# A change to a kernel

A Trainium2 kernel in raw Bass. Each change is traced through the code before it is run; then its result is given, and at the end why.

## The inputs

From the reference program:

~~~python
kernel_name = 'mk_decoder_preln_d4_seqx_r8_42da43'
~~~

The reference program's inputs, by name, type and shape:

~~~text
x: float32 [128, 64, 128]
ctx_1024: float32 [128, 64, 128]
mask_Bx1xSxS2_bf0: bool [128, 1, 64, 64]
L0_attn_Wq: float32 [128, 128]
L0_attn_Wk: float32 [128, 128]
L0_attn_Wv: float32 [128, 128]
L0_attn_Wo: float32 [128, 128]
L0_attn_bo: float32 [128]
L0_attn_Aq: float32 [16, 128]
L0_attn_Bq: float32 [128, 16]
L0_attn_Ak: float32 [16, 128]
L0_attn_Bk: float32 [128, 16]
L0_attn_Av: float32 [16, 128]
L0_attn_Bv: float32 [128, 16]
L0_attn_Ao: float32 [16, 128]
L0_attn_Bo: float32 [128, 16]
L0_xattn_w_q: float32 [128, 128]
L0_xattn_b_q: float32 [128]
L0_xattn_w_k: float32 [128, 128]
L0_xattn_b_k: float32 [128]
L0_xattn_w_v: float32 [128, 128]
L0_xattn_b_v: float32 [128]
L0_xattn_w_o: float32 [128, 128]
L0_xattn_b_o: float32 [128]
L0_ffn_gate_weight: float32 [64, 128]
L0_ffn_e_bias: float32 [64]
L0_ffn_w1: float32 [64, 64, 128]
L0_ffn_w2: float32 [64, 128, 64]
L0_ffn_w3: float32 [64, 64, 128]
L0_ffn_shared_gate: float32 [128, 128]
L0_ffn_shared_up: float32 [128, 128]
L0_ffn_shared_down: float32 [128, 128]
L1_attn_qkv_w: float32 [384, 128]
L1_attn_qkv_b: float32 [384]
L1_attn_proj_w: float32 [128, 128]
L1_attn_proj_b: float32 [128]
L1_attn_rel_pos_emb: float32 [255, 128]
L1_xattn_Wq: float32 [128, 128]
L1_xattn_bq: float32 [128]
L1_xattn_Wk: float32 [128, 128]
L1_xattn_bk: float32 [128]
L1_xattn_Wv: float32 [128, 128]
L1_xattn_bv: float32 [128]
L1_xattn_gamma: float32 [128]
L1_xattn_beta: float32 [128]
L1_ffn_w_gate: float32 [512, 128]
L1_ffn_w_up: float32 [512, 128]
L1_ffn_w_down: float32 [128, 512]
L2_attn_wq: float32 [128, 128]
L2_attn_wk: float32 [32, 128]
L2_attn_wv: float32 [32, 128]
L2_attn_wo: float32 [128, 128]
L2_xattn_wq: float32 [128, 128]
L2_xattn_wk: float32 [128, 128]
L2_xattn_wv: float32 [128, 128]
L2_xattn_wo: float32 [128, 128]
L2_xattn_bo: float32 [128]
L2_ffn_gate_w: float32 [16, 128]
L2_ffn_up_w: float32 [16, 512, 128]
L2_ffn_up_b: float32 [16, 512]
L2_ffn_gw: float32 [16, 512, 128]
L2_ffn_gb: float32 [16, 512]
L2_ffn_down_w: float32 [16, 128, 512]
L2_ffn_down_b: float32 [16, 128]
L2_ffn_sh_gate_w: float32 [256, 128]
L2_ffn_sh_up_w: float32 [256, 128]
L2_ffn_sh_down_w: float32 [128, 256]
L3_attn_Wq: float32 [128, 128]
L3_attn_bq: float32 [128]
L3_attn_Wk: float32 [8, 128]
L3_attn_Wv: float32 [8, 128]
L3_attn_bv: float32 [8]
L3_attn_Wo: float32 [128, 128]
L3_attn_bo: float32 [128]
L3_xattn_wq_w: float32 [128, 128]
L3_xattn_wq_b: float32 [128]
L3_xattn_wk_w: float32 [128, 128]
L3_xattn_wk_b: float32 [128]
L3_xattn_wv_w: float32 [128, 128]
L3_xattn_wv_b: float32 [128]
L3_xattn_wo_w: float32 [128, 128]
L3_xattn_wo_b: float32 [128]
L3_xattn_ln_g: float32 [128]
L3_xattn_ln_b: float32 [128]
L3_ffn_Wq: float32 [128, 128]
L3_ffn_Wk: float32 [128, 128]
L3_ffn_Wv: float32 [128, 128]
L3_ffn_Wo: float32 [128, 128]
L3_ffn_g1: float32 [128]
L3_ffn_b1: float32 [128]
L3_ffn_g2: float32 [128]
L3_ffn_b2: float32 [128]
L3_ffn_Wg: float32 [128, 8]
L3_ffn_W1: float32 [8, 128, 64]
L3_ffn_W2: float32 [8, 64, 128]
~~~

## The kernel

This version passes the check below. Parts that the changes do not touch are left out, as marked.

~~~python
from contextlib import ExitStack, contextmanager
import numpy as np
import concourse.bass as bass
from concourse import mybir
F32 = mybir.dt.float32
U8 = mybir.dt.uint8
U32 = mybir.dt.uint32
I32 = mybir.dt.int32
BF16 = mybir.dt.bfloat16
ALU = mybir.AluOpType
ACT = mybir.ActivationFunctionType
AX = mybir.AxisListType
P = 128
D = 128
S = 64
B = 128
T = B * S
TILES = T // P
QUADS = TILES // 4
QW = 4 * P
HEADS = 16
HD = D // HEADS
GROUPS = 4
GH = HEADS // GROUPS
EPS = 1e-5
MASKED = -1e9
LOWEST = -3e38
# ... lines 28 to 35 left out
QUERY_BIAS = {"L0_xattn", "L1_attn", "L1_xattn", "L3_attn", "L3_xattn"}
KEY_BIAS = {"L0_xattn", "L1_attn", "L1_xattn", "L3_xattn"}
# ... lines 38 to 204 left out
def tile_pipeline(eng, step, depth, count=TILES, unroll=2):
    lead = -(-depth // unroll) * unroll
    rounds = count // unroll
    for it in range(lead):
# ... lines 209 to 212 left out
    for it in range(unroll * rounds, count + depth - 1):
        step(it, it % unroll, count)
def ends_free(it, par):
    return it - par + 2
def active(it, back, ends):
# ... lines 218 to 224 stand in the diff
             "kblock_done", "qblock_done", "first_rows", "s2_psum", "exp_done", "v_done", "o_psum", "on_done"]
    if name in CROSS:
        names += ["ctx_loaded", "loads_passed"]
    if name != "L1_xattn":
        names += ["oT_done", "y_read"]
    if name != "L3_xattn":
        names += ["low_rows", "s1_psum", "mT_done", "max_raw", "max_rest", "max_done", "inv_done"]
# ... lines 232 to 239 left out
    if name == "L3_xattn":
        names += ["mask_done"]
    if name == "L3_ffn":
        names += ["pre_mv_part", "pre_mv_done", "pre_var_done", "pre_rstd_done", "pre_held"]
# ... lines 244 to 254 stand in the diff
    return max(0, min(count, it - back + 1))
X_LOADS = 8
class Part:
    def __init__(self, name, did, tile):
        self.name, self.did, self.tile = name, did, tile
        self.a = ATTENTIONS.index(name)
        self.softmax = name != "L3_xattn"
        self.projects = name != "L1_xattn"
        self.cross = name in CROSS
        self.added = name in MASK_ROWS or name == "L1_attn"
    def columns(self):
        return bass.ds(self.tile * P, P)
class Chain:
    def __init__(self, names):
        self.names, self.steady, self.total = names, None, TILES * len(names)
    def semaphores(self, k, new):
        self.yv_psum, self.front_psum = new("yv_psum"), new("front_psum")
        self.did = [{signal: new(f"{signal}_{name}") for signal in signals(name)} for name in self.names]
# ... lines 273 to 276 left out
    def part(self, it, back):
        s = self.stage(it, back)
        return None if s is None else Part(self.names[s], self.did[s], it - back - TILES * s)
    def name(self, it, back):
        if self.steady is not None:
# ... lines 282 to 288 stand in the diff
        return None, None
# ... lines 290 to 297 left out
        part = self.part(it, back)
        return part if part is not None and part.name == "L3_ffn" else None
    def paired(self, it):
        start, (post, back) = self.part(it, 0), self.normed(it, 0)
        return start is not None and post is not None and start.name == post.name == "L1_xattn"
# ... lines 303 to 309 stand in the diff
            lead = depth or max(depth_of(n) for n in self.names[max(0, s - 1):s + 1])
            first = -(-(TILES * s + lead) // NB)
            ahead = PRENORM if "L3_ffn" in self.names[s:s + 2] else 0
            last = (TILES * (s + 1) - ahead) // NB
            for it in range(at, NB * first):
                step(it, it % NB)
            self.steady = s
            with eng.Fori(first, last) as group:
                for u in range(NB):
                    step(NB * group + u, u)
            self.steady = None
            at = NB * last
        for it in range(at, self.total + (depth or depth_of(self.names[-1])) - 1):
            step(it, it % NB)
def after(eng, c, signal, it, back, each=1):
    if c.steady is None and it < back:
        return
    s = c.steady if c.steady is not None else min(len(c.names) - 1, (it - back) // TILES)
    if signal in c.did[s]:
        count = it - back - TILES * s + 1
        last = TILES + post_back("L1_xattn") if c.names[s] == "L1_xattn" and signal in MOMENTS else TILES
        eng.wait_ge(c.did[s][signal], each * (count if c.steady is not None else min(last, count)))
MOMENTS = ("mv_done", "var_done", "rstd_done", "nmr_done")
def moment(name, signal, it, back, later=0):
# ... lines 334 to 338 left out
def scores_read(c, it, back):
    return "guard_done" if c.name(it, back) == "L1_xattn" else "exp_done"
def head_pos(g, h):
    return (g % 2) * 512 + (g // 2) * GH * S + h * S
def attention_loads(k, sp, c):
    def stage_loads(s, name):
        did, first = c.did[s], TILES * s
        def passed(sem, value):
            if positive(value):
                sp.wait_ge(sem, value)
                sp.sem_inc(did["loads_passed"], 1)
# ... lines 350 to 376 stand in the diff
            stage_loads(s, name)
def attention_pool(k, pool, c):
    nc = k.nc
    def step(it, par):
        b1, b2, b3 = ((par - back) % NB for back in (1, 2, 3))
        start, norm, keys = c.part(it, 0), c.part(it, 1), c.part(it, 2)
# ... lines 383 to 385 left out
        post, pb = c.normed(it, 0)
        if c.steady is None and it == TILES and c.names[0] == "L0_attn":
            pool.wait_ge(k.loaded_late, k.late_total)
        early = c.prenormed(it, -PRENORM)
# ... lines 390 to 397 left out
        both = c.paired(it)
# ... lines 399 to 408 left out
        if start is not None and not both:
            after(pool, c, "mv_done", it, 0)
            nc.gpsimd.tensor_tensor(k.vareps[:, par, 0:1], k.meanvar[:, par, 1:2], k.eps[:, 0:1],
                                    ALU.add).then_inc(start.did["var_done"], 1)
            after(pool, c, "var_done", it, 0)
            nc.gpsimd.tensor_tensor(k.rstd[:, par, 0:1], k.vareps[:, par, 0:1], k.half_power[:, 0:1],
                                    ALU.pow).then_inc(start.did["rstd_done"], 1)
            after(pool, c, "rstd_done", it, 0)
# ... lines 417 to 423 stand in the diff
            after(pool, c, *moment(post.name, "var_done", it, pb))
            nc.gpsimd.tensor_tensor(k.rstd[:, buf, 1:2], k.vareps[:, buf, 1:2], k.half_power[:, 0:1],
                                    ALU.pow).then_inc(post.did[moment(post.name, "rstd_done", it, pb)[0]], 1)
            after(pool, c, *moment(post.name, "rstd_done", it, pb))
            nc.gpsimd.tensor_tensor(k.nmr[:, buf, 1:2], k.negmean[:, buf, 1:2], k.rstd[:, buf, 1:2],
# ... lines 429 to 435 stand in the diff
            qT = k.qT[:, b2, :].rearrange("p (o n) -> p o n", o=1).broadcast_to([P, GH, P])
            nc.gpsimd.tensor_tensor(k.qblock[:, b2, :, :], qT, masks, ALU.mult).then_inc(keys.did["qblock_done"], 1)
        if guarded is not None:
            after(pool, c, "v_raw", it, 3)
            pool_pause(k, pool, guarded.did["guard_pause"], 6, guarded.tile)
            nc.gpsimd.tensor_scalar(k.v_high[:, :], k.v_sum[:, b3, :], 0.0, None,
                                    ALU.max).then_inc(guarded.did["v_high_done"], 1)
            nc.gpsimd.tensor_scalar(k.v_low[:, :], k.v_sum[:, b3, :], 0.0, None,
# ... lines 444 to 450 stand in the diff
            name, xt = norm.name, stream_of(k, norm.name)[:, norm.columns()]
            after(pool, c, "held_done" if name == "L1_xattn" else "xn_done", it, 1)
            if name in POST_NORM:
                kept = k.held[:, norm.columns()]
                if name == "L3_xattn":
                    nc.gpsimd.tensor_tensor(kept, k.xn[:, b1, :], k.bo[:, norm.a, :],
                                            ALU.add).then_inc(norm.did["held_done"], 1)
# ... lines 458 to 460 left out
                nc.gpsimd.tensor_tensor(xt, xt, k.bo[:, norm.a, :], ALU.add).then_inc(norm.did["bias_done"], 1)
# ... lines 462 to 466 left out
def top_halves(ap):
    return ap.bitcast(BF16)[:, 1::2]
# ... lines 469 to 477 left out
def attention_pe(k, pe, c):
    nc = k.nc
    low, high = (0, 1), (2, 3)
    def weights(part, m):
        return k.attn_w[:, part.a, m, :]
# ... lines 483 to 506 left out
    def key_scores(part, buf, groups, first):
        for g in groups:
            rows = slice(32 * g, 32 * g + 32)
            for b in range(2):
                out, place = keys_at(part, g, b)
                mm = nc.tensor.matmul(
                    out.rearrange("p (h s) -> p h s", h=GH), k.kT[rows, buf, S * b:S * b + S],
                    k.qblock[rows, buf, :, S * b:S * b + S],
                    start=not part.softmax or first, stop=not part.softmax, tile_position=place)
        return mm
    def less_max(part, buf, h, groups):
        for g in groups:
            rows = slice(32 * g, 32 * g + 32)
            for b in range(2):
                out, place = keys_at(part, g, b)
                mm = nc.tensor.matmul(
                    out[:, S * h:S * h + S], k.pick_bf[rows, S * h:S * h + S], k.mT[rows, buf, S * b:S * b + S],
                    start=False, stop=groups == low and h == GH - 1, tile_position=place)
        return mm
    def mix(part, buf, hh):
        for u in range(2):
            h = 8 * u + hh
            at = head_pos(h // GH, h % GH)
            for b in range(2):
                r = 1 - b if part.softmax and u else b
                rows = slice(S * r, S * r + S)
                mm = nc.tensor.matmul(k.ps_o[S * b:S * b + S, u, S * hh:S * hh + S],
                                      k.probT[rows, buf, at:at + S],
# ... lines 535 to 544 stand in the diff
        score1 = score1 if score1 is not None and score1.softmax else None
        less = score2 if score2 is not None and score2.softmax else None
# ... lines 547 to 556 stand in the diff
                nc.tensor.matmul(k.ps_v[:, 0:S], source[:, 0:P], wv[:, 0:S], start=True, stop=True)
                mm = nc.tensor.matmul(k.ps_v[:, S:P], source[:, S:S + P], wv[:, S:P], start=True, stop=True)
# ... lines 559 to 605 stand in the diff
            if score2 is not None and score2.added:
                add_rows(score2, k.s2, 1, bk)
# ... lines 608 to 653 stand in the diff
                                     bias=k.norm_cols[:, 1:2])
                nc.scalar.activation(k.xnT[:, b1, 0:P], k.ps_xT, ACT.Identity, scale=k.norm_cols[:, 0:1],
                                     bias=k.norm_cols[:, 1:2]).then_inc(norm.did["xT_done"], 1)
            else:
                if not norm.cross:
# ... lines 659 to 665 stand in the diff
                nc.scalar.activation(k.qT[:, b2, :], k.ps_q, ACT.Copy)
            if project.name in KEY_BIAS:
                nc.scalar.activation(k.kT[:, b2, :], k.ps_k, ACT.Identity,
                                     bias=k.bqk[:, project.a, 1:2]).then_inc(project.did["kT_done"], 1)
# ... lines 670 to 682 stand in the diff
                nc.scalar.activation(k.held[:, start.columns()], k.x[:, start.columns()], ACT.Identity,
                                     scale=k.rstd[:, par, 0:1], bias=k.nmr[:, par, 0:1]).then_inc(start.did["held_done"], 1)
        post, back = c.normed(it, 1)
# ... lines 686 to 696 stand in the diff
    nc = k.nc
    def post_sums(part, back, it, par):
# ... lines 699 to 705 stand in the diff
        else:
# ... lines 707 to 726 stand in the diff
        nc.vector.bn_stats(k.post_stats[:, par, :], post).then_inc(part.did["post_mv_part"], 1)
        after(dve, c, "mv_part", it, 0)
        nc.vector.memset(k.pause[:, 0:1], 0.0)
        nc.vector.bn_aggr(k.meanvar[:, par, :], k.stats[:, par, :]).then_inc(start.did["mean_done"], 1)
        after(dve, c, "post_mv_part", it, back)
        nc.vector.memset(k.pause[:, 2:3], 0.0)
        nc.vector.bn_aggr(k.post_meanvar[:, par, :], k.post_stats[:, par, :]).then_inc(part.did["post_mean_done"], 1)
        after(dve, c, "mean_done", it, 0)
        after(dve, c, "post_mean_done", it, back)
        nc.vector.tensor_scalar(k.negmean[:, par, :], k.moments[:, par, :, 0], -1.0, None,
                                ALU.mult).then_inc(start.did["mv_done"], 1)
    def post_finish(part, back, it, par):
        buf = (par - back) % NB
        post, xt = k.post[:, buf, :], k.x[:, part.columns()]
        after(dve, c, "post_scaled", it, back)
        nc.vector.tensor_tensor(post, post, k.post_gain[:, 2 * POST_NORM[part.name], :],
                                ALU.mult).then_inc(part.did["post_gained"], 1)
        after(dve, c, "post_gained", it, back)
# ... lines 745 to 755 stand in the diff
        if early is not None:
            buf = (par + PRENORM - 1) % NB
            after(dve, c, "pre_rstd_done", it, 1 - PRENORM)
            nc.vector.tensor_scalar(k.held[:, early.columns()], k.x[:, early.columns()], k.pre[:, buf, 0:1],
                                    k.pre[:, buf, 3:4], ALU.subtract, ALU.mult).then_inc(early.did["pre_held"], 1)
        both = c.paired(it)
        finish, fb = c.normed(it, 2)
        post, pb = c.normed(it, 0)
# ... lines 764 to 767 left out
        if post is not None and not both:
# ... lines 769 to 785 stand in the diff
            dve.wait_ge(k.x_rest, (X_LOADS - 1) * c.loads)
        early = c.prenormed(it, -PRENORM)
        if early is not None:
            buf = (par + PRENORM) % NB
            after(dve, c, "pre_held", it, 0)
            nc.vector.bn_stats(k.pre_stats[:, buf, :], k.x[:, early.columns()]).then_inc(early.did["pre_mv_part"], 1)
            after(dve, c, "pre_mv_part", it, -PRENORM)
            nc.vector.memset(k.pause[:, 2:3], 0.0)
            nc.vector.bn_aggr(k.pre[:, buf, 0:2], k.pre_stats[:, buf, :]).then_inc(early.did["pre_mv_done"], 1)
# ... lines 795 to 801 stand in the diff
                               stream_of(k, start.name)[:, start.columns()]).then_inc(start.did["mv_part"], 1)
            after(dve, c, "mv_part", it, 0)
            nc.vector.memset(k.pause[:, 0:1], 0.0)
            nc.vector.bn_aggr(k.meanvar[:, par, 0:2], k.stats[:, par, :]).then_inc(start.did["mean_done"], 1)
            after(dve, c, "mean_done", it, 0)
# ... lines 807 to 814 stand in the diff
            inv = k.rowinv[:, :].rearrange("p (u h e) -> p u h e", u=2, e=1)
            sums = mixed(k)[:, :, :, HD:HD + 1]
            after(dve, c, "o_psum", it, mb)
            if mixes.name == "L1_xattn":
# ... lines 819 to 825 stand in the diff
            nc.vector.tensor_tensor(k.o[:, (par - mb) % NB, :].rearrange("p (u h d) -> p u h d", u=2, d=HD),
                                    mixed(k)[:, :, :, 0:HD], inv.broadcast_to([P, 2, HEADS // 2, HD]),
                                    ALU.mult).then_inc(mixes.did["on_done"], 1)
        if soft is not None:
# ... lines 830 to 835 left out
            if soft.name == "L1_xattn":
                nc.vector.tensor_scalar(whole, whole, LOWEST / 3, None, ALU.max).then_inc(soft.did["max_guarded"], 1)
                after(dve, c, "max_guarded", it, 3)
            nc.vector.tensor_tensor(max_part(k, b3, 1), whole, top_of(k, b3, 0),
                                    ALU.subtract).then_inc(soft.did["max_rest"], 1)
            after(dve, c, "max_rest", it, 3)
            nc.vector.tensor_tensor(max_part(k, b3, 2), max_part(k, b3, 1), top_of(k, b3, 1),
# ... lines 843 to 854 stand in the diff
def relative_rows(k, sp):
    sp.wait_ge(k.rel_out, 16)
    for row in range(S):
        for bias, first in [(k.relpos, 0), (k.relposT, 2 * P)]:
# ... lines 859 to 862 left out
    for bias in [k.relpos, k.relposT]:
# ... lines 864 to 866 left out
    for bias, c in [(k.relpos, C_FUTURE), (k.relposT, C_FUTURE_T)]:
# ... lines 868 to 878 left out
        self.before, self.length, self.passed = tile * length, length, 0
# ... lines 880 to 1295 left out
        self.NB = blocks
# ... lines 1297 to 1327 left out
def route_pass(k, ps, m, r):
    nc = k.nc
    E = r.E
# ... lines 1331 to 1583 left out
def score_pass(k, ps, m, r):
    nc = k.nc
    E = r.E
# ... lines 1587 to 1691 left out
    chunk, earlier = k.consts[:, C_CHUNK:C_CHUNK + P], k.consts[:, C_EARLIER:C_EARLIER + P]
# ... lines 1693 to 1815 left out
def find_slots(k, ps, r):
    nc = k.nc
    E, NB = r.E, r.NB
# ... lines 1819 to 1827 left out
        after = [k.prob[:, :, :].rearrange("p b n -> p (b n)").bitcast(BF16), wide[:, half * P:2 * half * P]]
        after = [a[:, 0:half * P] for a in after]
# ... lines 1830 to 1834 left out
        after = [k.held[:, :].bitcast(BF16)[:, 0:CW * NB]]
# ... lines 1836 to 1838 left out
    after = [a.rearrange("p (e b t) -> p e b t", b=NB, t=P) for a in after]
# ... lines 1840 to 1948 left out
def small_experts(k, ps, r):
    nc = k.nc
    E, F = r.E, 64
# ... lines 1952 to 2077 left out
def large_experts(k, ps, r):
    nc = k.nc
    H = 512
    NC = 4
    WC = 3 * 512 + 2 * NC + D
# ... lines 2083 to 2094 left out
    with nc.Block() as block:
# ... lines 2096 to 2218 left out
        def _(act):
            def step(it, u, ends):
                par = u % 2
                if active(it, 2, ends):
# ... lines 2223 to 2228 left out
                    for c in range(NC):
# ... lines 2230 to 2232 left out
                        nc.scalar.activation(gate[:, c % 2, :], ps[:, c % 2, :], ACT.Silu,
                                             bias=w[:, wb, 1536 + c:1536 + c + 1]).then_inc(k.g_silu, 1)
# ... lines 2235 to 2264 left out
def build(nc, d, stages):
    k = Kernel()
    k.nc, k.d, k.phases, k.x_loads = nc, d, 0, 0
    with ExitStack() as ctx:
        def sb(name, shape, dt=F32):
            return ctx.enter_context(nc.sbuf_tensor(name, shape, dt))
# ... lines 2271 to 2273 left out
        k.held = sb("held", [P, TILES * D])
        k.consts = sb("consts", [P, C_END])
        k.attn_w = sb("attn_w", [P, NA, 4, D])
        k.bqk = sb("bqk", [P, NA, 2])
# ... lines 2278 to 2285 left out
        k.rstd = sb("rstd", [P, NB, 2])
        k.negmean = sb("negmean", [P, NB, 2])
        k.eps = sb("eps", [P, 1])
        k.nmr = sb("nmr", [P, NB, 2])
        k.half_power = sb("half_power", [P, 1])
        k.pause = sb("pause", [P, 8])
        k.xn = sb("xn", [P, NB, D])
        k.xnT = sb("xnT", [P, NB, P + S])
        k.qT = sb("qT", [P, NB, P])
        k.kT = sb("kT", [P, NB, P])
        k.kblock = sb("kblock", [P, NB, GH, P])
        k.v9 = sb("v9", [P, NB, HEADS * (HD + 1) + S])
        k.rowmax = sb("rowmax", [P, NB, P])
        k.mT = sb("mT", [P, NB, P], BF16)
# ... lines 2300 to 2302 left out
        k.probT = sb("probT", [P, NB, HEADS * S])
        k.rowinv = sb("rowinv", [P, HEADS])
        k.o = sb("o", [P, NB, D])
        k.oT = sb("oT", [P, NB, P])
        k.post = sb("post", [P, NB, D])
# ... lines 2308 to 2311 left out
        k.z_dram = nc.dram_tensor("z_dram", (T, D), F32, kind="Internal").ap()
        k.pre_stats = sb("pre_stats", [P, NB, 6])
        k.pre = sb("pre", [P, NB, 4])
        k.post_stats = sb("post_stats", [P, NB, 6])
        k.post_meanvar = k.moments[:, :, 1, :]
# ... lines 2317 to 2319 left out
        k.maskadd = sb("maskadd", [P, NB, S])
# ... lines 2321 to 2324 left out
        k.ident_bf = sb("ident_bf", [P, P], BF16)
# ... lines 2326 to 2364 left out
        k.bits = sb("bits", [P, 3 * QUADS], I32)
# ... lines 2366 to 2382 stand in the diff
        k.r_gmask = sb("r_gmask", [P, 32])
# ... lines 2384 to 2396 left out
        k.row_le = k.probT[:, 2, :].rearrange("p (b u t) -> p b u t", b=2, u=4)
        k.c_thr = sb("c_thr", [P, 2, 1])
        k.c_count = sb("c_count", [P, 8])
# ... lines 2400 to 2406 stand in the diff
        k.g_gidx = sb("g_gidx", [P, 2, 4], U32)
        k.g_sidx = sb("g_sidx", [P, 2, 4], U32)
        k.g_wcol = sb("g_wcol", [P, 2, 4])
        def dram(name, shape):
            return nc.dram_tensor(name, shape, F32, kind="Internal").ap()
        k.x_dram = dram("x_dram", (T + P, D))
        k.cum_dram = dram("cum_dram", (64 * TILES, P))
# ... lines 2414 to 2424 stand in the diff
        k.s2 = ps[:, 2:4, :]
        k.ps_o = ps[:, 4:6, :]
        k.ps_q = ps[:, 6, 0:128]
        k.ps_k = ps[:, 6, 128:256]
        k.ps_mT = ps[:, 6, 256:384]
        k.ps_xT = ps[:, 6, 384:512]
        k.ps_y = ps[:, 7, 0:128]
        k.ps_v = ps[:, 7, 128:256]
        k.ps_oT = ps[:, 7, 256:384]
# ... lines 2434 to 2574 left out
def lay_out(i):
    z = np.zeros((D,), np.float32)
    zz = np.zeros((D, D), np.float32)
    qkv, b3 = i["L1_attn_qkv_w"], i["L1_attn_qkv_b"]
    def rep(w, times):
        return np.repeat(w.reshape(-1, HD, *w.shape[1:]), times, axis=0).reshape(-1, *w.shape[1:])
    weights = [
# ... lines 2582 to 2648 left out
~~~

## The check

Each version is built for the chip and then run in the instruction-level simulator with its race detector on. The run must end, and the outputs must be finite and agree with the reference within bounds. A version can fail by a data race, a semaphore race, a deadlock, NaN or inf, wrong values, a read of memory that it has not written, or a refusal by the build. The simulator fills memory that was never written with NaN and refuses most reads of bytes that still belong to an earlier tile.

## Change 1, to the kernel above

~~~diff
--- before.py
+++ after.py
@@ -218,7 +218,7 @@
     return ends is None or 0 <= it - back < ends
 def positive(value):
     return not isinstance(value, int) or value > 0
-NB = 3
+NB = 4
 CHAINS = [["L0_attn", "L0_xattn"], ["L1_attn", "L1_xattn"], ["L2_attn", "L2_xattn"], ["L3_attn", "L3_xattn", "L3_ffn"]]
 def signals(name):
     names = ["mv_part", "mean_done", "mv_done", "var_done", "rstd_done", "nmr_done", "xn_done", "kT_done", "xT_done",
@@ -244,11 +244,11 @@
     return names
 PRENORM = 2
 def depth_of(name):
-    return {"L1_xattn": 12, "L3_xattn": 10}.get(name, 8)
+    return {"L1_xattn": 13, "L3_xattn": 11}.get(name, 9)
 def mix_back(name):
-    return 6 if name == "L1_xattn" else 5
+    return 7 if name == "L1_xattn" else 6
 def post_back(name):
-    return {"L1_xattn": 9, "L3_xattn": 7}[name]
+    return {"L1_xattn": 10, "L3_xattn": 8}[name]
 def upto(it, back, ends, count=TILES):
     if ends is None:
         return it - back + 1
@@ -282,7 +282,7 @@
             return self.names[self.steady]
         return self.names[max(0, min(len(self.names) - 1, (it - back) // TILES))]
     def mixing(self, it):
-        for back in (5, 6):
+        for back in (6, 7):
             part = self.part(it, back)
             if part is not None and mix_back(part.name) == back:
                 return part, back
@@ -303,7 +303,7 @@
     def fronts(self, it):
         if self.steady is not None:
             return it
-        return min(self.total + (1 if self.names[-1] == "L3_xattn" else 3), it)
+        return min(self.total + (1 if self.names[-1] == "L3_xattn" else 4), it)
     def run(self, eng, step, depth=None):
         at = 0
         for s, name in enumerate(self.names):
@@ -350,27 +350,27 @@
         def step(it, par, ends):
             par += first
             if active(it, 1, ends):
-                passed(c.yv_psum, first + it - 3)
+                passed(c.yv_psum, first + it - NB)
                 passed(did["ctx_loaded"], 32 * upto(it - 1, 1, ends))
                 buf = (par - 1) % NB
                 sp.dma_start(k.ctxT[:, buf, 0:P],
                              k.d["ctxT"][:, bass.ds((it - 1) * P, P)]).then_inc(did["ctx_loaded"], 16)
                 sp.dma_start(k.ctxT[:, buf, P:P + S],
                              k.d["ctxT"][:, bass.ds((it - 1) * P, S)]).then_inc(did["ctx_loaded"], 16)
-            if name == "L1_xattn" and active(it, 7, ends):
-                passed(did["z_stored"], 32 * upto(it - 1, 7, ends))
-                passed(did["on_done"], upto(it, 7, ends))
+            if name == "L1_xattn" and active(it, 8, ends):
+                passed(did["z_stored"], 32 * upto(it - 1, 8, ends))
+                passed(did["on_done"], upto(it, 8, ends))
                 for b in range(2):
-                    sp.dma_start(k.z_dram[bass.ds((it - 7) * P + S * b, S), :]
+                    sp.dma_start(k.z_dram[bass.ds((it - 8) * P + S * b, S), :]
                                   .rearrange("s c -> (s c)").rearrange("(h q d) -> q h d", h=HEADS, d=HD),
-                                 k.o[S * b:S * b + S, (par - 7) % NB, :].rearrange("p (h d) -> p h d", d=HD)
+                                 k.o[S * b:S * b + S, (par - 8) % NB, :].rearrange("p (h d) -> p h d", d=HD)
                                  ).then_inc(did["z_stored"], 16)
-            if name == "L1_xattn" and active(it, 8, ends):
-                passed(did["z_loaded"], 16 * upto(it - 1, 8, ends))
-                passed(did["z_stored"], 32 * upto(it, 8, ends))
-                passed(did["post_sum"], upto(it, 11, ends))
-                sp.dma_start(k.z[:, (par - 8) % NB, :],
-                             k.z_dram[bass.ds((it - 8) * P, P), :]).then_inc(did["z_loaded"], 16)
+            if name == "L1_xattn" and active(it, 9, ends):
+                passed(did["z_loaded"], 16 * upto(it - 1, 9, ends))
+                passed(did["z_stored"], 32 * upto(it, 9, ends))
+                passed(did["post_sum"], upto(it, 9 + NB, ends))
+                sp.dma_start(k.z[:, (par - 9) % NB, :],
+                             k.z_dram[bass.ds((it - 9) * P, P), :]).then_inc(did["z_loaded"], 16)
         tile_pipeline(sp, step, depth_of(name), unroll=NB)
     for s, name in enumerate(c.names):
         if name in CROSS:
@@ -417,7 +417,7 @@
             nc.gpsimd.tensor_tensor(k.nmr[:, par, 0:1], k.negmean[:, par, 0:1], k.rstd[:, par, 0:1],
                                     ALU.mult).then_inc(start.did["nmr_done"], 1)
         if post is not None and not both:
-            buf = (par - pb) % NB
+            buf = par
             after(pool, c, *moment(post.name, "mv_done", it, pb))
             nc.gpsimd.tensor_tensor(k.vareps[:, buf, 1:2], k.post_meanvar[:, buf, 1:2], k.eps[:, 0:1],
                                     ALU.add).then_inc(post.did[moment(post.name, "var_done", it, pb)[0]], 1)
@@ -429,7 +429,7 @@
                                     ALU.mult).then_inc(post.did[moment(post.name, "nmr_done", it, pb)[0]], 1)
         if keys is not None:
             after(pool, c, "kT_done", it, 2)
-            after(pool, c, "s2_psum", it, 5)
+            after(pool, c, "s2_psum", it, 2 + NB)
             kT = k.kT[:, b2, :].rearrange("p (o n) -> p o n", o=1).broadcast_to([P, GH, P])
             masks = k.key_scale[:, keys.a, :].rearrange("p (h o) -> p h o", o=1).broadcast_to([P, GH, P])
             nc.gpsimd.tensor_tensor(k.kblock[:, b2, :, :], kT, masks, ALU.mult).then_inc(keys.did["kblock_done"], 1)
@@ -444,7 +444,7 @@
                                     ALU.min).then_inc(guarded.did["v_low_done"], 1)
             after(pool, c, "v_high_done", it, 3)
             after(pool, c, "v_low_done", it, 3)
-            after(pool, c, "o_psum", it, 6)
+            after(pool, c, "o_psum", it, 3 + NB)
             nc.gpsimd.tensor_tensor(values(k, b3), heads_of(k.v_low[:, :]), heads_of(k.v_high[:, :]),
                                     ALU.add).then_inc(guarded.did["v_done"], 1)
         if norm is not None:
@@ -535,10 +535,22 @@
                                       k.v9[rows, buf, (HD + 1) * h:(HD + 1) * h + S],
                                       start=True, stop=True, tile_position=(S * r, S * b))
         return mm
+    def values_mixable(mixes, it, mb):
+        if mixes is not None:
+            after(pe, c, "exp_done", it, mb)
+            after(pe, c, "v_done", it, mb)
+            after(pe, c, "on_done", it, mb + 1)
+    def scores_writable(score1, score2, it):
+        if score1 is not None:
+            after(pe, c, "max_done", it, 4)
+            after(pe, c, "kblock_done", it, 3)
+        if score2 is not None:
+            after(pe, c, scores_read(c, it, 6), it, 6)
+            after(pe, c, "qblock_done", it, 5)
     def step(it, par):
-        b1, b2, b3, b4, b5, b6, b7 = ((par - back) % NB for back in (1, 2, 3, 4, 5, 6, 7))
-        norm, project, score1, score2 = c.part(it, 1), c.part(it, 2), c.part(it, 3), c.part(it, 4)
-        value, turn, out = score1, c.part(it, 6), c.part(it, 7)
+        b1, b2, b3, b5, b7, b8 = ((par - back) % NB for back in (1, 2, 3, 5, 7, 8))
+        norm, project, score1, score2 = c.part(it, 1), c.part(it, 2), c.part(it, 3), c.part(it, 5)
+        value, turn, out = score1, c.part(it, 7), c.part(it, 8)
         turn = turn if turn is not None and turn.projects else None
         out = out if out is not None and out.projects else None
         mixes, mb = c.mixing(it)
@@ -547,10 +559,10 @@
         mm = None
         if value is not None or turn is not None or out is not None:
             after(pe, c, values_read(c, it, 4), it, 4)
-            after(pe, c, "y_read", it, 8)
-            after(pe, c, "oT_done", it, 7)
+            after(pe, c, "y_read", it, 9)
+            after(pe, c, "oT_done", it, 8)
         if out is not None:
-            mm = nc.tensor.matmul(k.ps_y, k.oT[:, b7, :], weights(out, 3), start=True, stop=True)
+            mm = nc.tensor.matmul(k.ps_y, k.oT[:, b8, :], weights(out, 3), start=True, stop=True)
         if value is not None:
             source, wv = k.ctxT[:, b3, :] if value.cross else k.xnT[:, b3, :], weights(value, 2)
             if value.softmax:
@@ -559,47 +571,42 @@
             else:
                 mm = nc.tensor.matmul(k.ps_v, source[:, 0:P], wv, start=True, stop=True)
         if turn is not None:
-            after(pe, c, "on_done", it, 6)
-            mm = nc.tensor.transpose(k.ps_oT, k.o[:, b6, :], k.ident)
+            after(pe, c, "on_done", it, 7)
+            mm = nc.tensor.transpose(k.ps_oT, k.o[:, b7, :], k.ident)
         if mm is not None:
             mm.then_inc(c.yv_psum, 1)
         mm = None
         after(pe, c, "kT_done", it, 3)
         if c.steady is None:
             after(pe, c, "xT_done", it, 2)
-            after(pe, c, "mT_done", it, 5)
+            after(pe, c, "mT_done", it, 6)
         if project is not None:
             if project.cross:
                 after(pe, c, "ctx_loaded", it, 2, each=32)
             nc.tensor.matmul(k.ps_q, weights(project, 0), k.xnT[:, b2, 0:P], start=True, stop=True)
             mm = nc.tensor.matmul(k.ps_k, weights(project, 1),
                                   k.ctxT[:, b2, 0:P] if project.cross else k.xnT[:, b2, 0:P], start=True, stop=True)
-        if mixes is not None:
-            after(pe, c, "exp_done", it, mb)
-            after(pe, c, "v_done", it, mb)
-            if not mixes.projects or not mixes.softmax:
-                after(pe, c, "on_done", it, mb + 1)
-        if score2 is not None:
-            after(pe, c, scores_read(c, it, 5), it, 5)
-        if score1 is not None:
-            after(pe, c, "max_done", it, 4)
-            after(pe, c, "kblock_done", it, 3)
-        if score2 is not None and (score1 is None or score1.did is not score2.did):
-            after(pe, c, "kblock_done", it, 4)
-        if score2 is not None:
-            after(pe, c, "qblock_done", it, 4)
+        early = less is None or any(part is not None and part.added for part in (score1, score2))
+        if less is None:
+            values_mixable(mixes, it, mb)
+            scores_writable(score1, score2, it)
         if norm is not None:
             after(pe, c, "xn_done", it, 1)
             mm = nc.tensor.transpose(k.ps_xT, k.xn[:, b1, :], k.ident)
         if less is not None:
-            after(pe, c, "max_done", it, 4)
-            mm = nc.tensor.matmul(k.ps_mT, top_halves(k.rowmax[:, b4, :]), k.ident_bf[:, :], start=True, stop=True)
+            values_mixable(mixes, it, mb)
+            if early:
+                scores_writable(score1, score2, it)
+            after(pe, c, "max_done", it, 5)
+            mm = nc.tensor.matmul(k.ps_mT, top_halves(k.rowmax[:, b5, :]), k.ident_bf[:, :], start=True, stop=True)
         if mm is not None:
             mm.then_inc(c.front_psum, 1)
         if mixes is not None:
             for hh in range(HEADS // 2):
                 mm = mix(mixes, (par - mb) % NB, hh)
             mm.then_inc(mixes.did["o_psum"], 1)
+        if not early:
+            scores_writable(score1, score2, it)
         for bk in range(2):
             if score1 is not None and score1.added:
                 add_rows(score1, k.s1, 0, bk)
@@ -608,46 +615,46 @@
         if score1 is not None:
             query_scores(score1, b3, low).then_inc(score1.did["low_rows"], 1)
         if score2 is not None:
-            mm = key_scores(score2, b4, high, first=not score2.added)
+            mm = key_scores(score2, b5, high, first=not score2.added)
             if less is not None:
-                after(pe, c, "mT_done", it, 4)
+                after(pe, c, "mT_done", it, 5)
                 for h in range(GH):
-                    mm = less_max(less, b4, h, high)
+                    mm = less_max(less, b5, h, high)
             mm.then_inc(score2.did["first_rows"], 1)
         if score1 is not None:
             after(pe, c, "low_rows", it, 3)
             query_scores(score1, b3, high).then_inc(score1.did["s1_psum"], 1)
         if score2 is not None:
-            after(pe, c, "first_rows", it, 4)
-            mm = key_scores(score2, b4, low, first=False)
+            after(pe, c, "first_rows", it, 5)
+            mm = key_scores(score2, b5, low, first=False)
             if less is not None:
                 for h in range(GH):
-                    mm = less_max(less, b4, h, low)
+                    mm = less_max(less, b5, h, low)
             mm.then_inc(score2.did["s2_psum"], 1)
-    c.run(pe, step, depth=8)
+    c.run(pe, step, depth=9)
 def attention_act(k, act, c):
     nc = k.nc
     def step(it, par):
-        b1, b2, b3, b4, b5, b6 = ((par - back) % NB for back in (1, 2, 3, 4, 5, 6))
-        start, norm, project, value, soft, plain, turn = (c.part(it, back) for back in range(7))
+        b1, b2, b3, b5, b6, b7 = ((par - back) % NB for back in (1, 2, 3, 5, 6, 7))
+        start, norm, project, value, soft, plain, turn = (c.part(it, back) for back in (0, 1, 2, 3, 5, 6, 7))
         turn = turn if turn is not None and turn.projects else None
         soft = soft if soft is not None and soft.softmax else None
         plain = plain if plain is not None and plain.name == "L3_xattn" else None
         if turn is not None:
             act.wait_ge(c.yv_psum, it - 2)
-            after(act, c, "y_read", it, 7)
+            after(act, c, "y_read", it, 8)
             if c.name(it, 3) in VALUE_BIAS:
                 after(act, c, values_read(c, it, 3), it, 3)
-            nc.scalar.activation(k.oT[:, b6, :], k.ps_oT, ACT.Copy).then_inc(turn.did["oT_done"], 1)
+            nc.scalar.activation(k.oT[:, b7, :], k.ps_oT, ACT.Copy).then_inc(turn.did["oT_done"], 1)
         if value is not None and value.name not in VALUE_BIAS:
             act.wait_ge(c.yv_psum, it - 2)
-            after(act, c, "y_read", it, 7)
-            after(act, c, "o_psum", it, 6)
+            after(act, c, "y_read", it, 8)
+            after(act, c, "o_psum", it, 3 + NB)
             nc.scalar.activation(values(k, b3), heads_of(k.ps_v), ACT.Copy).then_inc(value.did["v_done"], 1)
         if norm is not None or project is not None or soft is not None:
             act.wait_ge(c.front_psum, c.fronts(it))
         if soft is not None:
-            nc.scalar.activation(k.mT[:, b4, :], k.ps_mT, ACT.Copy).then_inc(soft.did["mT_done"], 1)
+            nc.scalar.activation(k.mT[:, b5, :], k.ps_mT, ACT.Copy).then_inc(soft.did["mT_done"], 1)
         if norm is not None:
             if norm.name == "L3_ffn":
                 nc.scalar.activation(k.xnT[:, b1, P:P + S], k.ps_xT[:, 0:S], ACT.Identity, scale=k.norm_cols[:, 0:1],
@@ -659,7 +666,7 @@
                     nc.scalar.activation(k.xnT[:, b1, P:P + S], k.ps_xT[:, 0:S], ACT.Copy)
                 nc.scalar.activation(k.xnT[:, b1, 0:P], k.ps_xT, ACT.Copy).then_inc(norm.did["xT_done"], 1)
         if project is not None:
-            after(act, c, "s2_psum", it, 5)
+            after(act, c, "s2_psum", it, 2 + NB)
             if project.name in QUERY_BIAS:
                 nc.scalar.activation(k.qT[:, b2, :], k.ps_q, ACT.Identity, bias=k.bqk[:, project.a, 0:1])
             else:
@@ -670,13 +677,13 @@
             else:
                 nc.scalar.activation(k.kT[:, b2, :], k.ps_k, ACT.Copy).then_inc(project.did["kT_done"], 1)
         if plain is not None:
-            after(act, c, "o_psum", it, 5)
-            nc.scalar.activation(k.o[:, b5, :].rearrange("p (u h d) -> p u h d", u=2, d=HD),
+            after(act, c, "o_psum", it, 6)
+            nc.scalar.activation(k.o[:, b6, :].rearrange("p (u h d) -> p u h d", u=2, d=HD),
                                  mixed(k)[:, :, :, 0:HD], ACT.Copy).then_inc(plain.did["on_done"], 1)
         if start is not None:
             after(act, c, "nmr_done", it, 0)
-            if c.name(it, 3) == "L3_xattn":
-                after(act, c, "held_done", it, 3)
+            if c.name(it, NB) == "L3_xattn":
+                after(act, c, "held_done", it, NB)
             nc.scalar.activation(k.xn[:, par, :], stream_of(k, start.name)[:, start.columns()], ACT.Identity,
                                  scale=k.rstd[:, par, 0:1], bias=k.nmr[:, par, 0:1]).then_inc(start.did["xn_done"], 1)
             if start.name == "L1_xattn":
@@ -686,11 +693,11 @@
         if post is not None:
             buf = (par - back) % NB
             after(act, c, *moment(post.name, "nmr_done", it, back, 1))
-            nc.scalar.activation(k.post[:, buf, :], k.post[:, buf, :], ACT.Identity, scale=k.rstd[:, buf, 1:2],
-                                 bias=k.nmr[:, buf, 1:2]).then_inc(post.did["post_scaled"], 1)
+            nc.scalar.activation(k.post[:, buf, :], k.post[:, buf, :], ACT.Identity, scale=k.rstd[:, b1, 1:2],
+                                 bias=k.nmr[:, b1, 1:2]).then_inc(post.did["post_scaled"], 1)
         if soft is not None:
-            after(act, c, "s2_psum", it, 4)
-            nc.scalar.activation(k.probT[:, b4, :], k.s2.rearrange("p c n -> p (c n)"), ACT.Exp).then_inc(
+            after(act, c, "s2_psum", it, 5)
+            nc.scalar.activation(k.probT[:, b5, :], k.s2.rearrange("p c n -> p (c n)"), ACT.Exp).then_inc(
                 soft.did["guard_done" if soft.name == "L1_xattn" else "exp_done"], 1)
     c.run(act, step)
 def attention_dve(k, dve, c):
@@ -699,7 +706,7 @@
         name, buf = part.name, (par - back) % NB
         post, kept = k.post[:, buf, :], k.held[:, part.columns()]
         after(dve, c, "held_done", it, back)
-        after(dve, c, "post_done", it, back + 3)
+        after(dve, c, "post_done", it, back + NB)
         if name == "L1_xattn":
             after(dve, c, "z_loaded", it, back, each=16)
             nc.vector.tensor_tensor(post, k.z[:, buf, :], kept, ALU.add).then_inc(part.did["post_sum"], 1)
@@ -707,20 +714,21 @@
             dve.wait_ge(c.yv_psum, it - 2)
             nc.vector.tensor_tensor(post, kept, k.ps_y, ALU.add).then_inc(part.did["y_read"], 1)
         after(dve, c, "post_sum" if name == "L1_xattn" else "y_read", it, back)
-        nc.vector.bn_stats(k.post_stats[:, buf, :], post).then_inc(part.did["post_mv_part"], 1)
+        nc.vector.bn_stats(k.post_stats[:, par, :], post).then_inc(part.did["post_mv_part"], 1)
         after(dve, c, "post_mv_part", it, back)
         nc.vector.memset(k.pause[:, 1:2], 0.0)
-        nc.vector.bn_aggr(k.post_meanvar[:, buf, 0:2], k.post_stats[:, buf, :]).then_inc(part.did["post_mean_done"], 1)
+        nc.vector.bn_aggr(k.post_meanvar[:, par, 0:2], k.post_stats[:, par, :]).then_inc(part.did["post_mean_done"], 1)
         after(dve, c, "post_mean_done", it, back)
-        nc.vector.tensor_scalar(k.negmean[:, buf, 1:2], k.post_meanvar[:, buf, 0:1], -1.0, None,
+        nc.vector.tensor_scalar(k.negmean[:, par, 1:2], k.post_meanvar[:, par, 0:1], -1.0, None,
                                 ALU.mult).then_inc(part.did[moment(part.name, "mv_done", it, back)[0]], 1)
     def joint_sums(start, part, back, it, par):
-        post = k.post[:, par, :]
+        buf = (par - back) % NB
+        post = k.post[:, buf, :]
         after(dve, c, "held_done", it, back)
-        after(dve, c, "post_done", it, back + 3)
+        after(dve, c, "post_done", it, back + NB)
         after(dve, c, "z_loaded", it, back, each=16)
-        nc.vector.tensor_tensor(post, k.z[:, par, :], k.held[:, part.columns()], ALU.add).then_inc(part.did["post_sum"], 1)
-        after(dve, c, "nmr_done", it, 3)
+        nc.vector.tensor_tensor(post, k.z[:, buf, :], k.held[:, part.columns()], ALU.add).then_inc(part.did["post_sum"], 1)
+        after(dve, c, "nmr_done", it, NB)
         nc.vector.bn_stats(k.stats[:, par, :], k.x[:, start.columns()]).then_inc(start.did["mv_part"], 1)
         after(dve, c, "post_sum", it, back)
         nc.vector.memset(k.pause[:, 1:2], 0.0)
@@ -745,11 +753,11 @@
         after(dve, c, "bias_done", it, back)
         nc.vector.tensor_tensor(xt, xt, post, ALU.add).then_inc(part.did["post_done"], 1)
     def step(it, par):
-        b3, b4, b5 = ((par - back) % NB for back in (3, 4, 5))
-        start, value, out = c.part(it, 0), c.part(it, 3), c.part(it, 7)
+        b3, b5, b6 = ((par - back) % NB for back in (3, 5, 6))
+        start, value, out = c.part(it, 0), c.part(it, 3), c.part(it, 8)
         out = out if out is not None and out.projects and out.name not in POST_NORM else None
         soft = value if value is not None and value.softmax else None
-        plain, guard = c.part(it, 4), c.part(it, 5)
+        plain, guard = c.part(it, 5), c.part(it, 6)
         plain = plain if plain is not None and plain.name == "L3_xattn" else None
         guard = guard if guard is not None and guard.name == "L1_xattn" else None
         early = c.prenormed(it, 1 - PRENORM)
@@ -769,17 +777,17 @@
             post_sums(post, pb, it, par)
         if out is not None:
             xt = stream_of(k, out.name)[:, out.columns()]
-            after(dve, c, "bias_done", it, 7)
+            after(dve, c, "bias_done", it, 8)
             dve.wait_ge(c.yv_psum, it - 2)
             nc.vector.tensor_tensor(xt, xt, k.ps_y, ALU.add).then_inc(out.did["y_read"], 1)
         if value is not None and value.name in VALUE_BIAS:
             bias = k.bv[:, value.a, :]
             dve.wait_ge(c.yv_psum, it - 2)
             if value.name == "L1_xattn":
-                after(dve, c, "v_done", it, 6)
+                after(dve, c, "v_done", it, 3 + NB)
                 nc.vector.tensor_tensor(k.v_sum[:, b3, :], k.ps_v, bias, ALU.add).then_inc(value.did["v_raw"], 1)
             else:
-                after(dve, c, "o_psum", it, 6)
+                after(dve, c, "o_psum", it, 3 + NB)
                 nc.vector.tensor_tensor(values(k, b3), heads_of(k.ps_v), heads_of(bias),
                                         ALU.add).then_inc(value.did["v_done"], 1)
         if c.steady is None and it == TILES // X_LOADS and c.loads:
@@ -795,7 +803,7 @@
         if start is not None and not both:
             if c.steady is None and early is None:
                 after(dve, c, "pre_held", it, 0)
-            after(dve, c, "nmr_done", it, 3)
+            after(dve, c, "nmr_done", it, NB)
             if early is not None:
                 nc.vector.memset(k.pause[:, 3:4], 0.0)
             nc.vector.bn_stats(k.stats[:, par, :],
@@ -807,8 +815,8 @@
             nc.vector.tensor_scalar(k.negmean[:, par, 0:1], k.meanvar[:, par, 0:1], -1.0, None,
                                     ALU.mult).then_inc(start.did["mv_done"], 1)
         if guard is not None:
-            after(dve, c, "guard_done", it, 5)
-            nc.vector.tensor_scalar(k.probT[:, b5, :], k.probT[:, b5, :], 0.0, None,
+            after(dve, c, "guard_done", it, 6)
+            nc.vector.tensor_scalar(k.probT[:, b6, :], k.probT[:, b6, :], 0.0, None,
                                     ALU.max).then_inc(guard.did["exp_done"], 1)
         mixes, mb = c.mixing(it)
         if mixes is not None and mixes.softmax:
@@ -819,7 +827,7 @@
                 nc.vector.tensor_scalar(inv, sums, 1e-30, None, ALU.max).then_inc(mixes.did["sum_done"], 1)
                 after(dve, c, "sum_done", it, mb)
                 nc.vector.reciprocal(k.rowinv[:, :], k.rowinv[:, :]).then_inc(mixes.did["inv_done"], 1)
-                after(dve, c, "z_stored", it, mb + 3, each=32)
+                after(dve, c, "z_stored", it, mb + NB, each=32)
             else:
                 nc.vector.reciprocal(inv, sums).then_inc(mixes.did["inv_done"], 1)
             after(dve, c, "inv_done", it, mb)
@@ -843,12 +851,12 @@
                                     ALU.subtract).then_inc(soft.did["max_done"], 1)
         if plain is not None:
             mask = k.mask_raw[:, bass.ds(plain.tile * (S // 4), S // 4)].bitcast(U8)
-            nc.vector.tensor_scalar(k.maskadd[:, b4, :], mask, LOWEST, -LOWEST, ALU.mult,
+            nc.vector.tensor_scalar(k.maskadd[:, b5, :], mask, LOWEST, -LOWEST, ALU.mult,
                                     ALU.mult).then_inc(plain.did["mask_done"], 1)
-            after(dve, c, "mask_done", it, 4)
-            after(dve, c, "s2_psum", it, 4)
-            add = k.maskadd[:, b4, :].rearrange("p (h s) -> p h s", h=1).broadcast_to([P, HEADS, S])
-            nc.vector.tensor_tensor(k.probT[:, b4, :].rearrange("p (h s) -> p h s", h=HEADS),
+            after(dve, c, "mask_done", it, 5)
+            after(dve, c, "s2_psum", it, 5)
+            add = k.maskadd[:, b5, :].rearrange("p (h s) -> p h s", h=1).broadcast_to([P, HEADS, S])
+            nc.vector.tensor_tensor(k.probT[:, b5, :].rearrange("p (h s) -> p h s", h=HEADS),
                                     k.s2.rearrange("p c (h s) -> p (c h) s", s=S), add,
                                     ALU.add).then_inc(plain.did["exp_done"], 1)
     c.run(dve, step)
@@ -2366,17 +2374,14 @@
         k.r_score = sb("r_score", [P, 2, 256])
         k.r_w = sb("r_w", [P, 2, 256])
         k.r_sel = sb("r_sel", [P, 2, 256])
-        k.r_sfc = sb("r_sfc", [P, 256])
-        k.r_sfc2 = sb("r_sfc2", [P, 2, 256])
+        k.r_sfc2 = k.probT[:, 0, 0:512].rearrange("p (b n) -> p b n", b=2)
         k.r_gs2 = sb("r_gs2", [P, 2, 32])
-        k.r_tour = sb("r_tour", [P, 3, 32 * 7])
         k.q_negmean = sb("q_negmean", [P, 2, 4])
         k.q_nmr = sb("q_nmr", [P, 2, 4])
         k.minus_one = sb("minus_one", [P, 1])
         k.pause_act = sb("pause_act", [P, 1])
-        k.r_left = sb("r_left", [P, 256])
-        k.r_gmax = sb("r_gmax", [P, 32, 8])
-        k.r_gs = sb("r_gs", [P, 32])
+        k.r_left = k.probT[:, 0, 512:768]
+        k.r_gmax = k.probT[:, 0, 768:1024].rearrange("p (g e) -> p g e", e=8)
         k.r_gtop = sb("r_gtop", [P, 32])
         k.r_gplace = sb("r_gplace", [P, 4, 8], U32)
         k.r_geq = sb("r_geq", [P, 4, 8, 4])
@@ -2400,7 +2405,7 @@
         k.c_cand = sb("c_cand", [P, 3])
         k.c_reached = sb("c_reached", [P, 3])
         k.c_best = sb("c_best", [P, 1])
-        k.c_work = k.kblock[:, :, :, :].rearrange("p b c n -> p (b c n)").bitcast(BF16).rearrange("p (j n) -> p j n", j=3)
+        k.c_work = k.kblock[:, 0:3, :, :].rearrange("p b c n -> p (b c n)").bitcast(BF16).rearrange("p (j n) -> p j n", j=3)
         k.e_gidx = sb("e_gidx", [P, 4, 1], U32)
         k.e_sidx = sb("e_sidx", [P, 2, 1], U32)
         k.e_wcol = sb("e_wcol", [P, 2, 1])
@@ -2414,11 +2419,11 @@
         k.score_dram = dram("score_dram", (16, T))
         routed = {"L0_ffn": Routed("L0_ffn", 64, 1, 128, {"table": dram("table0", (T + P, D + 64))}),
                   "L2_ffn": Routed("L2_ffn", 16, 8, 256, {"table": dram("table2", (T + P, D + 16))})}
-        k.rel_emb = sb("rel_emb", [P, 4, D])
+        k.rel_emb = k.held[:, 8 * D:12 * D].rearrange("p (a c) -> p a c", a=4)
         k.rel_table = sb("rel_table", [P, 4, HEADS])
-        k.rel_tableT = sb("rel_tableT", [HEADS, 4 * P])
+        k.rel_tableT = k.held[0:HEADS, 12 * D:16 * D]
         k.rel_dram = nc.dram_tensor("rel_dram", (HEADS, 4 * P), F32, kind="Internal").ap()
-        lora = sb("lora", [16, 8, D])
+        lora = k.held[0:16, 0:8 * D].rearrange("p (m n) -> p m n", m=8)
         ps = ctx.enter_context(nc.psum_tensor("ps", [P, 8, 512], F32))
         k.ident = k.consts[:, C_ID:C_ID + P]
         k.s1 = ps[:, 0:2, :]
~~~

### Trace

1. The hunks in order.
 - NB 3 to 4: every NB-deep buffer gets a fourth slot.
 - depth_of, mix_back, post_back, mixing: all one later.
 - fronts: cap total+4.
 - SP: ctxT guard `first + it - NB`; z store at 8, z load at 9, post_sum at 9+NB.
 - Pool: `buf = par` for post moments; s2_psum at 2+NB, o_psum at 3+NB.
 - PE: two wait helpers; key scores at 5, turn at 7, out at 8; ps_mT (bank 6) reads rowmax at 5; depth 9.
 - ACT: mT and exp at 5, plain at 6, oT at 7; post moments read at b1.
 - DVE: moments indexed by par, out at 8, plain at 5, guard at 6.
 - build: r_sfc, r_tour, r_gs dropped; r_sfc2, r_left, r_gmax placed in probT slot 0; c_work takes kblock slots 0 to 2; rel_emb, rel_tableT and lora placed in held.

2. Do the loop bounds fit? For chain L1, stage 0: lead 9, first = 3, so `it` 0..11 is unrolled, then 12..63 in the loop. Stage 1: lead 13, first = ceil(77/4) = 20, so 64..79 unrolled, 80..127 looped, tail to 139. The last post tile 127 finishes at 127+10+2 = 139. PE uses depth 9: steady from 76, where even a wait at 9 would name tile 67, still in its stage. Tail to total+7, where out handles the last tile of a projecting chain. For L3_xattn before L3_ffn, last = 126//4 = 31, stopping at 124, before prenorm begins at 126. Bounds hold.

3. yv_psum: value runs from it = 3, turn at 7, out at 8, one increment per trip, so the count at `it` is it-2. At the end of a projecting chain value lasts to total+2, turn to total+6, out to total+7, without a gap. `act.wait_ge(c.yv_psum, it - 2)` is exact. front_psum starts with norm at 1; less at 5 ends at total+4, matching the new cap; with L3_xattn last, project ends at total+1, also matching.

4. ctxT: SP at `it` loads tile it-1 over tile it-5. PE last reads that as value at it-2, where yv_psum becomes it-4. The guard is it-NB = it-4, offset by first. Slot (par+64-1)%4 is the tile's slot. Closed.

5. Bank 6. PE writes ps_q at `it`; ACT at it-1 read mT (tile it-6), xT (it-2), then kT (it-3). `kT_done` at 3 is the last of these on ACT's strict FIFO; outside steady trips `xT_done` at 2 and `mT_done` at 6 are added. Moving the norm transpose ahead of the score waits leaves it behind this wait and `xn_done`.

6. Bank 7. PE waits values at 4, y_read at 9, oT_done at 8: exactly trip it-1. ACT and DVE both read this bank, and the Trainium skill's PSUM page makes even two reads in one bank and quadrant a collision. ACT waits `y_read` at 8, this trip's DVE read, and for a biased value `values_read` at 3 before ps_oT. The readers stay ordered.

7. Banks 4 and 5. The old code waited on_done only for some parts; the turn's on_done wait covered the rest. Now turn waits tile it-7 and values_mixable also waits mb+1. For mb = 6 that is it-7, DVE's trip it-1. At L1's change of stage, tile 63 mixes at 69, nothing at 70, tile 64 at 71 with on_done at 8, tile 63. L3_xattn's plain copy on ACT is at 6 and waits o_psum at 6. Closed.

8. Banks 0 to 3. Can a score write slip past its wait? With less None, early is true and the waits come at the top; with less and added rows they come before ps_mT; otherwise `if not early:` puts them after the mix. Each path precedes add_rows and query_scores, and none is taken twice. max_done at 4 frees s1; scores_read at 6 frees s2 from trip it-1. key_scores reads kT and qblock, hence qblock_done at 5; dropping kblock_done for score2 loses nothing it reads, and kblock_done at 3 covers score1.

9. Slots with period 4.
 - qT, kT, kblock, qblock: tile it-2 replaces it-6, whose key scores ran on PE at it-1; s2_psum at 6 names it-6.
 - v9: it-3 replaces it-7; o_psum at 7 covers mixing at it-1, or at `it` for L1_xattn.
 - probT: it-5 replaces it-9, mixed at it-3 or it-2; the s2_psum wait for this trip follows both on PE.
 - oT: it-7 replaces it-11, read by out at it-3, covered by yv_psum.
 - mT and xnT: front_psum follows their last PE reads.
 - o: tile it-10 was turned at it-3; L1_xattn also waits z_stored at mb+NB.

10. Is there a cycle over v9 in L1_xattn? Pool at `it` waits o_psum of it-7, made by PE at `it`. That mix needs exp_done from DVE's guard at it-1, whose guard_done came from ACT at it-2. PE at `it` needs kblock_done of it-3 and nmr work from pool's trip it-1. ACT's exp needs s2_psum at `it`, after mT_done, which ACT issues earlier in that trip. No edge returns to pool's trip `it` before the mix.

11. Post moments. L1_xattn now has back 10, and 10%4 = 2, so a tile slot no longer equals par; joint_sums writes both columns through par. post_sums, pool and joint_sums use par in trip `it`; ACT scales at normed(it,1), so b1 is that par. post and z keep (par-back)%NB, equal to SP's (par-9)%4 one trip earlier. Reuse after 4 trips follows `post_done` at back+NB, itself after ACT's scaling. MOMENTS total 64 + 10: posts 118..127 run at 128..137 unpaired. Pool's paired lines are left out.

12. z: the load of tile it-9 overwrites tile it-13, guarded by `upto(it, 9 + NB, ends)`, and follows z_stored for its own tile. DVE waits z_loaded at 10.

13. Space: the printed large buffers grow by about 12 KB per partition (probT 4096, kblock 2048, and so on). Removed: 1024+2048+2688+1024+1024+128+2048+2048+4096 = 16128 bytes. That is more than the printed buffers add; the full total cannot be formed.

14. Aliases. held is 8192 columns; lora 0..1023 on 16 partitions, rel_emb 1024..1535, rel_tableT 1536..2047 are disjoint, with unchanged shapes. Attention's printed held writes belong to the post-norm L1_xattn, L3_xattn and L3_ffn; L0 uses none. find_slots does use held; its order against `rel_out` lies in left-out lines. r_sfc2 0..511, r_left 512..767, r_gmax 768..1023 exactly fill slot 0, apart from row_le in slot 2. c_work keeps 3*512 words, viewed as [P,3,1024] bf16. Uses of other scratch in probT are left out, as any of r_sfc, r_tour, r_gs would be; no printed line reads the dropped names.

15. Forecast: every printed wait moves with its producer, and no fault was found. The riskiest new access is the post moments by par, closed by b1 on ACT and `buf = par` on pool. The remaining risk is the scratch aliases in held and probT, where a clash would be a race or wrong values. A pass is expected.

Verdict before the run: it passes the check (chance of passing: 80 in 100).

### Result

The version passed the check. It also gave the right result on a Trainium2 chip.

## Why change 1 passed

A near version failed with a data race:

~~~text
PsumBankConflict: PSUM bank conflict (core 0): Activation READ(ps) and the earlier PE WRITE(ps) both use PSUM bank 6, partitions 0-31, and nothing orders them: the earlier instruction is PE instruction #12 and engine Activation is only synchronized with PE instructions through #11.
Prior Instruction I-939 :  PE Matmult wait:S[xn_done_L0_attn_phase1]>=2 out=[dt.float32@ps_set+3456:[[4096, 128], [1, 128]]] in=[dt.float32@consts_set:[[1557, 128], [1, 128]], dt.float32@xn_set+128:[[512, 128], [1, 128]]] start_tensor_calc=True stop_tensor_calc=True is_transpose=True tile_size=(128, 128) tile_position=(0, 0)  update:S[xT_psum_L0_attn_phase1]++1
[cut]
~~~

From that version to this one (the hunks that bear on the fault; 2 others are left out):

~~~diff
--- before.py
+++ after.py
@@ -222,5 +222,5 @@
 CHAINS = [["L0_attn", "L0_xattn"], ["L1_attn", "L1_xattn"], ["L2_attn", "L2_xattn"], ["L3_attn", "L3_xattn", "L3_ffn"]]
 def signals(name):
-    names = ["mv_part", "mean_done", "mv_done", "var_done", "rstd_done", "nmr_done", "xn_done", "kT_done", "xT_psum", "xT_done",
+    names = ["mv_part", "mean_done", "mv_done", "var_done", "rstd_done", "nmr_done", "xn_done", "kT_done", "xT_done",
              "kblock_done", "qblock_done", "first_rows", "s2_psum", "exp_done", "v_done", "o_psum", "on_done"]
     if name in CROSS:
@@ -303,6 +303,6 @@
     def fronts(self, it):
         if self.steady is not None:
-            return it - 1
-        return min(self.total + 3, it - 1)
+            return it
+        return min(self.total + (1 if self.names[-1] == "L3_xattn" else 4), it)
     def run(self, eng, step, depth=None):
         at = 0
@@ -582,7 +587,16 @@
             mm = nc.tensor.matmul(k.ps_k, weights(project, 1),
                                   k.ctxT[:, b2, 0:P] if project.cross else k.xnT[:, b2, 0:P], start=True, stop=True)
+        early = less is None or any(part is not None and part.added for part in (score1, score2))
+        if less is None:
+            values_mixable(mixes, it, mb)
+            scores_writable(score1, score2, it)
+        if norm is not None:
+            after(pe, c, "xn_done", it, 1)
+            mm = nc.tensor.transpose(k.ps_xT, k.xn[:, b1, :], k.ident)
         if less is not None:
+            values_mixable(mixes, it, mb)
+            if early:
+                scores_writable(score1, score2, it)
             after(pe, c, "max_done", it, 5)
-            values_mixable(mixes, it, mb)
             mm = nc.tensor.matmul(k.ps_mT, top_halves(k.rowmax[:, b5, :]), k.ident_bf[:, :], start=True, stop=True)
         if mm is not None:
@@ -592,13 +606,6 @@
                 mm = mix(mixes, (par - mb) % NB, hh)
             mm.then_inc(mixes.did["o_psum"], 1)
-        if score1 is not None:
-            after(pe, c, "max_done", it, 4)
-            after(pe, c, "kblock_done", it, 3)
-        if score2 is not None:
-            after(pe, c, scores_read(c, it, 6), it, 6)
-            after(pe, c, "qblock_done", it, 5)
-        if norm is not None:
-            after(pe, c, "xn_done", it, 1)
-            nc.tensor.transpose(k.ps_xT, k.xn[:, b1, :], k.ident).then_inc(norm.did["xT_psum"], 1)
+        if not early:
+            scores_writable(score1, score2, it)
         for bk in range(2):
             if score1 is not None and score1.added:
@@ -645,8 +652,18 @@
             after(act, c, "o_psum", it, 3 + NB)
             nc.scalar.activation(values(k, b3), heads_of(k.ps_v), ACT.Copy).then_inc(value.did["v_done"], 1)
-        if project is not None or soft is not None:
+        if norm is not None or project is not None or soft is not None:
             act.wait_ge(c.front_psum, c.fronts(it))
         if soft is not None:
             nc.scalar.activation(k.mT[:, b5, :], k.ps_mT, ACT.Copy).then_inc(soft.did["mT_done"], 1)
+        if norm is not None:
+            if norm.name == "L3_ffn":
+                nc.scalar.activation(k.xnT[:, b1, P:P + S], k.ps_xT[:, 0:S], ACT.Identity, scale=k.norm_cols[:, 0:1],
+                                     bias=k.norm_cols[:, 1:2])
+                nc.scalar.activation(k.xnT[:, b1, 0:P], k.ps_xT, ACT.Identity, scale=k.norm_cols[:, 0:1],
+                                     bias=k.norm_cols[:, 1:2]).then_inc(norm.did["xT_done"], 1)
+            else:
+                if not norm.cross:
+                    nc.scalar.activation(k.xnT[:, b1, P:P + S], k.ps_xT[:, 0:S], ACT.Copy)
+                nc.scalar.activation(k.xnT[:, b1, 0:P], k.ps_xT, ACT.Copy).then_inc(norm.did["xT_done"], 1)
         if project is not None:
             after(act, c, "s2_psum", it, 2 + NB)
@@ -660,15 +677,4 @@
             else:
                 nc.scalar.activation(k.kT[:, b2, :], k.ps_k, ACT.Copy).then_inc(project.did["kT_done"], 1)
-        if norm is not None:
-            after(act, c, "xT_psum", it, 1)
-            if norm.name == "L3_ffn":
-                nc.scalar.activation(k.xnT[:, b1, P:P + S], k.ps_xT[:, 0:S], ACT.Identity, scale=k.norm_cols[:, 0:1],
-                                     bias=k.norm_cols[:, 1:2])
-                nc.scalar.activation(k.xnT[:, b1, 0:P], k.ps_xT, ACT.Identity, scale=k.norm_cols[:, 0:1],
-                                     bias=k.norm_cols[:, 1:2]).then_inc(norm.did["xT_done"], 1)
-            else:
-                if not norm.cross:
-                    nc.scalar.activation(k.xnT[:, b1, P:P + S], k.ps_xT[:, 0:S], ACT.Copy)
-                nc.scalar.activation(k.xnT[:, b1, 0:P], k.ps_xT, ACT.Copy).then_inc(norm.did["xT_done"], 1)
         if plain is not None:
             after(act, c, "o_psum", it, 6)
~~~

The easiest place to break is PSUM bank 6, which holds `ps_q`, `ps_k`, `ps_mT` and `ps_xT`. PE writes the bank and ACT reads it. The PSUM skill page forbids two engines in one bank and quadrant together, whatever the columns, and the message applies that rule.

In the near version `front_psum` was raised before the norm transpose, which carried its own `xT_psum`. ACT's wait, `it - 1`, therefore released reads of the bank while that transpose was still to come. The message shows it: the transpose waits `xn_done_L0_attn_phase1` >= 2, so it is tile 1 in trip 2, PE #12, and ACT is synchronized only through #11. The reader is cut. It is likely the `ps_q` copy, since the `xT` read waited on `xT_psum`.

Here the transpose into `k.ps_xT` stands before `mm.then_inc(c.front_psum, 1)`, so the increment rides on the trip's last bank 6 write. ACT waits for `c.fronts(it)`, now `it` because norm begins at trip 1, before its first read of the bank. The change's cap `total + 4` matches the last `less` trip.

In the other direction ACT's `kT` copy is now its last read of the bank, so where the previous trip projected, PE's `kT_done` at 3 covers all of its reads; outside steady trips `xT_done` at 2 and `mT_done` at 6 cover the rest.

The trace in hindsight. Steps 3 and 5 decide the case. Step 3 counts `front_psum` from norm at trip 1 to total+4, and step 5 orders PE's next writes behind `kT_done` at 3. Neither says outright that the increment follows all bank 6 writes of a trip, the point the near run broke, so the closure is partial. Step 7's counts (tile 63 at 69, tile 64 at 71) and step 13's 16128 bytes recount correctly.

Steps 11, 13 and 14 left doubts on left-out lines: Pool's paired branch, the full space total, and the scratch users of `held` and `probT`. The result settles that the build fits and that no fault showed there in the simulator. The separate chip run gave the right result.

To carry over. When several PE writes into one PSUM bank share one semaphore, check that the increment sits on the last of them, that the reader's count matches the first trip that raises it, and that the wait guarding the next writes names the reader's last read.
